# A change to a kernel

A Trainium2 kernel in raw Bass. Each change is traced through the code before it is run; then its result is given, and at the end why.

## The inputs

From the reference program:

~~~python
kernel_name = 'mk_conv_seq_d4_conv_nchw512_r2_53d69e'
~~~

The reference program's inputs, by name, type and shape:

~~~text
x: float32 [8, 256, 32, 32]
L0_conv_concepts: float32 [128, 32]
L0_conv_w_theta: float32 [32, 256]
L0_conv_w_phi: float32 [32, 256]
L0_conv_w_g: float32 [32, 256]
L0_conv_w_o: float32 [256, 32]
L0_conv_gamma_sa: float32 []
L0_conv_gamma_moca: float32 []
L1_conv_conv_w: float32 [10, 256]
L1_conv_conv_b: float32 [10]
L1_conv_lin1_w: float32 [40, 10]
L1_conv_lin2_w: float32 [10, 40]
L1_conv_gamma: float32 [1]
L2_conv_gn_scale: float32 [256]
L2_conv_gn_bias: float32 [256]
L2_conv_w_qkv: float32 [768, 256]
L2_conv_b_qkv: float32 [768]
L2_conv_w_proj: float32 [256, 256]
L2_conv_b_proj: float32 [256]
L3_conv_norm_w: float32 [256]
L3_conv_norm_b: float32 [256]
L3_conv_qkv_w: float32 [768, 256]
L3_conv_qkv_b: float32 [768]
L3_conv_proj_w: float32 [256, 256]
L3_conv_proj_b: float32 [256]
~~~

## The kernel

This version passes the check below. Parts that the changes do not touch are left out, as marked.

~~~python
from contextlib import ExitStack
import concourse.bass as bass
from concourse import mybir
B, C, N, P = 8, 256, 1024, 128
CT = C // P
HALF = 512
MT = N // P
D = 32
H = P // D
K = 10
STEPS = 2 * MT
EXPS = H * STEPS
SLOTS = 7
TILES_HALF = MT // 2
# ... lines 15 to 20 left out
NHEAD = C // D
# ... lines 22 to 24 left out
P_COLS = CT * C
W3_COLS = CT * 3 * C
PAIRS = 8
TOK = 8
# ... lines 29 to 31 left out
FRONT_UNITS = ((0,), (1,), (2,), (3,), (4,), (5, 6), (7,), ())
class Tally:
    def __init__(self):
        self.k = 0
    def add(self, n=1):
        self.k += n
        return self.k
    def now(self):
        return self.k
class Ring:
    def __init__(self):
        self.free, self.step = list(range(SLOTS)), []
    def place(self):
        if self.step:
            return self.step.pop(0)
        self.free.append(self.free.pop(0))
        return self.free[-1]
    def skip(self, n):
        for _ in range(n):
# ... lines 51 to 58 stand in the diff
            if not self.free:
                self.free.append(held.pop(0))
            self.step.append(self.free.pop(0))
            return self.step[-1]
        for _ in range(H):
            held.append(take())
        for job in jobs:
            for n in range(places(job, single)):
                slot = take()
                held.insert(2 * n + 1 if job[0] == "max" else len(held), slot)
        self.free += held
def places(job, single):
    if job[0] == "v":
        return 2 if single else 1
    return {"max": 2, "late": 2, "stats": 0, "negate": 0, "apply": 0, "reread": 0, "concepts": 4, "softmax": 0, "turn": 4,
            "classes": 2, "norms": 2, "pool": 0, "regate": 0, "write": 4}.get(job[0], 1)
def wait(eng, sem, value):
    if value > 0:
        eng.wait_ge(sem, value)
# ... lines 78 to 83 left out
    for half in range(2):
# ... lines 85 to 119 left out
ENTRY = ([(1, ("apply",))] + list(zip((2, 3, 5, 7, 8, 10, 11, 12), (("front", _n) for _n in range(UNITS))))
         + [(MT + 1, ("stats", 0, 2)), (MT + 3, ("stats", 1, 2)), (MT + 5, ("gn", 0, 2)), (MT + 7, ("gn", 1, 2))])
def after_jobs():
    jobs = window_jobs(nxt=False, side=[(3, ("spread", -1))] + list(zip(AFTER_AT, AFTER)))
# ... lines 124 to 137 left out
def program(nc, x, w_l0, w_o, w_o_t, concepts, concepts_t, gammas, conv_w, conv_wt, conv_b, lin1_t, lin2_t,
# ... lines 139 to 144 left out
    with ctx:
        def sb(name, shape, dt=f32):
            return ctx.enter_context(nc.sbuf_tensor(name, shape, dt))
        def sem(name):
            return ctx.enter_context(nc.semaphore(name))
# ... lines 150 to 179 left out
        WP_ALL = WREG2[:, 0:P_COLS + CT]
        WP = WP_ALL[:, 0:P_COLS].rearrange("p (t c) -> p t c", t=CT)
        BP = WP_ALL[:, P_COLS:P_COLS + CT]
# ... lines 183 to 192 left out
        MASKS = WREG2[0:TOK, P_COLS + 8 + C:P_COLS + 8 + C + P + 64]
        def exps(s, pair):
            return PR[:, (2 * s + pair) % 8, :]
# ... lines 196 to 203 left out
        M3 = sb("M3", [P, PAIRS * 4])
        R3 = sb("R3", [P, 2, PAIRS * 4])
        OT = ACC[:, :, :]
        MA = sb("MA", [TOK, P], bf16)
        MB = sb("MB", [TOK, HALF], bf16)
# ... lines 209 to 226 left out
        WO = sb("WO", [P, H, C])
# ... lines 228 to 269 left out
        RING_SUM, RING_LAST = 6, 5
        FRONT = RB[:, 0, :]
        CP = [SUM[:, C * n:C * n + C].rearrange("p (r j g) -> p r j g", r=PAIRS, j=4) for n in range(2)]
# ... lines 273 to 277 left out
        SC = [WO[:, n, :].rearrange("p (r j g) -> p r j g", r=PAIRS, j=4) for n in range(2)]
        PTK = WO[:, 2:4, :].rearrange("p s (h j g) -> p s h j g", h=NHEAD, j=4)
# ... lines 280 to 287 left out
        ring_free = sem("ring_free")
# ... lines 289 to 296 left out
        half_kept = sem("half_kept")
# ... lines 298 to 308 left out
        wqk_in = sem("wqk_in")
        wv_in = sem("wv_in")
        wp_in = sem("wp_in")
        gn_ready = sem("gn_ready")
        var_ready = sem("var_ready")
        pool_gn = sem("pool_gn")
        xn_ready = sem("xn_ready")
        y_ready = sem("y_ready")
        y_out = sem("y_out")
        w3_in = sem("w3_in")
        masks_in = sem("masks_in")
        masked = sem("masked")
        consts3 = sem("consts3")
        qk_full3 = sem("qk_full3")
        qk_kept3 = sem("qk_kept3")
        v_full3 = sem("v_full3")
        v_kept3 = sem("v_kept3")
        s_full3 = sem("s_full3")
        s_used3 = sem("s_used3")
        s_ready3 = sem("s_ready3")
        e_done3 = sem("e_done3")
        p_ready3 = sem("p_ready3")
        p_in3 = sem("p_in3")
        pv_pool3 = sem("pv_pool3")
        pv_dve3 = sem("pv_dve3")
        p_kept3 = sem("p_kept3")
        o_ready3 = sem("o_ready3")
        tr_done3 = sem("tr_done3")
        ot_done3 = sem("ot_done3")
        block = ctx.enter_context(nc.Block())
        def iteration(i, window):
            u = 2 * i + 2
            last = isinstance(i, int) and i == B - 1
            first = isinstance(i, int) and i == 0
            window(u, 0, window_jobs(post=not first, gn=True, ahead=int(first), trail=not first), i)
            window(u + 1, 1, window_jobs(nxt=not last, ahead=0 if last else 2, side=ENTRY if last else ()), i)
        TILES = MT * B
        P_DMAS = PAIRS
        def tokens(n):
            i = n % MT
            first = QUARTER * (i % 4) + P * (i // 4)
            return slice(first, first + P)
        def super_tile(ap, st):
# ... lines 352 to 357 stand in the diff
        def _(sp):
            def load(dst, src, s):
                sp.dma_start(dst, src).then_inc(s, 16)
            load(WL0[:, :, :], w_l0.rearrange("(t p) o -> p t o", p=P), w_first)
            for b in range(H):
                load(X[:, b], x_d[b], x_in[0])
            load(CST[:, :], consts, cst_in)
            load(GAM[:, :], gammas.broadcast_to([P, 3]), w_in)
            load(CON[:, :], concepts, w_in)
            sp.wait_ge(zeroed, 1)
            load(CWT[:, :, 0:K], conv_wt.rearrange("(t p) o -> p t o", p=P), w_in)
            load(L2T[:, 0:K], lin2_t, w_in)
            load(WON[:, :, :], w_o.rearrange("(t p) l -> p t l", p=P), w_in)
            for j in range(H):
                load(WOT[D * j:D * j + D, :], w_o_t, w_in)
                load(CONT[D * j:D * j + D, j, :], concepts_t, w_in)
                load(CW[D * j:D * j + K, :], conv_w, w_in)
                load(CB[D * j:D * j + K, :], conv_b, w_in)
                load(L1T[D * j:D * j + K, :], lin1_t, w_in)
            for b in range(H, B):
                load(X[:, b], x_d[b], x_in[1])
            for g in range(2):
                sp.wait_ge(x_final, g + 1)
                for b in range(H * g, H * g + H):
                    load(out_d[b], X[:, b], x_out)
                if g == 0:
                    sp.wait_ge(x_out, 16 * H)
                    load(XIN, out_d[0], xin_in)
                    load(WQK_ALL, qk_pack, wqk_in)
                    load(WV_ALL, v_pack, wv_in)
            def sp_iteration(i):
                first = i == 0
                wait(sp, xn_ready, CT * (i + 1))
                load(XIN, out_d[(i + 1) % B], xin_in)
                if first:
                    sp.wait_ge(x_out, 16 * B)
                    load(WP_ALL, p_pack, wp_in)
                    load(P3_ALL, p3_pack, w3_in)
                    load(W3_ALL, w3_pack, w3_in)
                    load(B3, b3_row.broadcast_to([2, C]), masks_in)
                    load(MASKS, masks, masks_in)
                else:
                    wait(sp, y_ready, i)
                    load(out_d[i - 1], XRES, y_out)
                wait(sp, y_out, 16 * i)
                load(XRES, out_d[i], xres_in)
            for i in range(B):
                sp_iteration(i)
            def load_xres(b):
                for t in range(CT):
                    load(XRES3[b % 2][t], out_d[b, :, t], xres_in)
            def next_xin(b):
                if b == 1:
                    sp.wait_ge(xn_ready, CT * (B + 1))
                else:
                    sp.wait_ge(v_full3, MT * (b - 1))
                load(xn3(b), out_d[b], xin_in)
            def share(b, st):
                S = 2 * b + st
                sp.wait_ge(p_ready3, S + 1)
# ... lines 418 to 426 stand in the diff
                    load(out_d[b, :, t], XRES3[b % 2][t], y_out)
            next_xin(1)
            for b in range(B):
# ... lines 430 to 439 stand in the diff
                if b < B - 2:
                    next_xin(b + 2)
                share(b, 0)
                if b > 1:
                    sp.wait_ge(y_out, 16 * (B + CT * (b - 1)))
                    load_xres(b)
                share(b, 1)
                if b > 0:
                    store(b - 1)
            store(B - 1)
            sp.wait_ge(y_out, 16 * (B + CT * B))
        @block.tensor
        def _(pe):
            ring = Ring()
            drained, exped, kept = Tally(), Tally(), Tally()
            held, flipped, kept_qk = {}, {}, {}
            pe_need = Tally()
            mm = nc.tensor.matmul
            def fill(reader, tally, back):
                slot = ring.place()
                if slot in held:
                    wait(pe, *held[slot])
                held[slot] = (reader, tally.now() - back)
                return RING[slot]
            def fill_until(reader, value):
                slot = ring.place()
                if slot in held:
                    wait(pe, *held[slot])
                held[slot] = (reader, value)
                return RING[slot]
            def bank():
                drained.add()
                return fill(ring_free, drained, 0)
            def all_read():
                wait(pe, ring_free, drained.now())
# ... lines 475 to 482 left out
            def qk_l0(g, which, half):
                placed_l0(g, which, half)
                kept_qk[g, which, half] = drained.now()
# ... lines 486 to 492 left out
            def max_scores(u, par, half, n):
                keys, t, pair = n // (2 * TILES_HALF), n // 2 % TILES_HALF, n % 2
                if n % (2 * TILES_HALF) == 0:
                    wait(pe, ring_free, max(kept_qk[u, 0, half], kept_qk[u, 1, keys]))
                first = HALF * half + P * t
                for h in (2 * pair, 2 * pair + 1):
# ... lines 499 to 501 left out
            def flip(u, half):
# ... lines 503 to 506 left out
                flipped[half] = drained.now()
            def scores(u, par, s):
                half, mt = s // MT, s % MT
                if mt == 0:
                    wait(pe, ring_free, max(kept_qk[u, 0, half], kept_qk[u, 1, 0], kept_qk[u, 1, 1]))
# ... lines 512 to 527 left out
                if mt == 0:
                    wait(pe, ring_free, flipped[half])
# ... lines 530 to 533 left out
            def values(u, par, s):
                half, mt = s // MT, s % MT
                if mt == 0:
                    wait(pe, half_kept, 2 * (2 * u + half) - 1)
# ... lines 538 to 545 left out
            def sums(n):
                kept.add(2)
                dst = fill(half_kept, kept, 0)
# ... lines 549 to 567 left out
            def qk_product(u, which, half, batch, unit):
# ... lines 569 to 576 left out
                kept_qk[u, which, half] = drained.now()
# ... lines 578 to 582 left out
            def output_product(o, half, batch):
                dst = bank()
                if o == 0:
                    pe.wait_ge(wp_in, 16)
                    wait(pe, norm_done, 2 * (2 * batch + 4) - 1 + half)
                for t in range(CT):
                    last = mm(dst, WP[:, t, P * o:P * o + P], OH[t][half],
                              start=(t == 0), stop=(t == CT - 1))
                last.then_inc(ring_full, 1)
# ... lines 592 to 594 left out
            def front_qk(b, unit):
                which, pair = unit // 4, unit % 4
# ... lines 597 to 606 left out
                for h in (2 * pair, 2 * pair + 1):
# ... lines 608 to 618 left out
            def first_values(n):
                dst = (AV[:, :], FRONT)[n % 2]
                if n == 0:
                    pe.wait_ge(consts3, 1)
                    pe.wait_ge(half_kept, 2 * (2 * (2 * B + 2)) - 1)
# ... lines 624 to 631 left out
            def window(u, par, jobs, i):
                for s in range(STEPS):
                    ring.begin(jobs[s], i is None)
# ... lines 635 to 637 left out
                    for job in jobs[s][:len(jobs[s]) - len(behind)] + [("values",)] + behind:
# ... lines 639 to 667 left out
                        elif job[0] == "post":
                            output_product(*job[1:], i - 1)
# ... lines 670 to 784 left out
            ring.reset()
# ... lines 786 to 795 left out
            ring.reset()
            for i in range(B):
                iteration(i, window)
            def scores3(b, st):
                pe.wait_ge(qk_kept3, 2 * UNITS * (b + 1))
                wait(pe, s_used3, 2 * b + st)
                for j in range(4):
                    mm(S4[:, j, :], MA[:, :], MB[:, :], start=True, stop=False, skip_group_check=True)
                for g in range(2 * PAIRS):
                    cg, pair = g % 2, g // 2
                    for j in range(4):
                        first = P * st + 2 * TOK * pair + TOK * cg
                        row = slice(D * j, D * j + D)
                        last = mm(S4[64 * cg:64 * cg + 64, j, 64 * pair:64 * pair + 64],
                                  QD[b % 2][row, first:first + TOK, :].rearrange("p t h -> p (t h)"),
                                  KD[b % 2][row, :, first:first + TOK],
                                  start=False, stop=True, skip_group_check=True)
                last.then_inc(s_full3, 1)
            def transpose3(n):
                pe.wait_ge(o_ready3, n + 1)
                wait(pe, ot_done3, n)
                pe.wait_ge(v_kept3, min(TILES, n + MT + 5))
                for t in range(CT):
                    last = nc.tensor.transpose(AV[:, P * t:P * t + P],
                                               O3[n % 2][:, P * t:P * t + P], IDENT)
                last.then_inc(tr_done3, 1)
            def project3(b, st, o):
                pe.wait_ge(ot_done3, MT * b + 4 * st + 4)
                dst = bank()
                for t in range(CT):
                    last = mm(quarters(dst), WP3[:, t, P * o:P * o + P], super_tile(OT[:, t, :], st),
                              start=(t == 0), stop=(t == CT - 1))
                last.then_inc(ring_full, 1)
            for reader, value in held.values():
                wait(pe, reader, value)
# ... lines 831 to 840 stand in the diff
                    if b < B - 1:
                        for unit in FRONT_UNITS[k]:
# ... lines 843 to 862 stand in the diff
        def _(act):
            cs = Tally()
            ring = Ring()
            def keep_values(u, par, half):
                wait(act, av_done, STEPS * u + MT * (half + 1))
                wait(act, norm_done, 2 * u + half)
                nc.scalar.activation(OH[par][half], AV[:, :], ACT.Copy).then_inc(half_kept, 1)
            def keep_sums(n):
                wait(act, half_done, n + 1)
                wait(act, norm_done, n)
                nc.scalar.activation(RC[:, :], RING[ring.place()], ACT.Copy).then_inc(half_kept, 1)
                wait(act, half_kept, 2 * n + 2)
                act.dma_start(R16[:, :],
                              RC[0:P:D, :].rearrange("h (p c) -> h p c", p=D)).then_inc(sums_in, 16)
            def return_inverse(n):
                wait(act, inverted, n + 1)
                act.dma_start(RC[0:P:D, :].rearrange("h (p c) -> h p c", p=D),
                              R16[:, :]).then_inc(inverse_in, 16)
            def apply3(batch):
                wait(act, pool_gn, 4 * (batch + 1))
                src = XIN if batch == B else xn3(batch - B)
                for t in range(CT):
                    nc.scalar.activation(xn3(batch - B)[:, t], src[:, t], ACT.Identity, bias=GB[:, t:t + 1],
                                         scale=GA[:, t:t + 1]).then_inc(xn_ready, 1)
            def keep_qk(b, unit, bank):
                which, pair = unit // 4, unit % 4
                act.wait_ge(qk_full3, UNITS * b + unit + 1)
                for h in (2 * pair, 2 * pair + 1):
# ... lines 891 to 898 left out
            def keep_v(b, i):
                n = MT * b + i
                act.wait_ge(v_full3, n + 1)
                wait(act, pv_pool3, n - 2 * MT + 1)
# ... lines 903 to 905 left out
            def window(u, par, jobs, i):
                early = par == 1 and i is None
                for s in range(STEPS):
                    ring.begin(jobs[s], i is None)
# ... lines 910 to 913 left out
                    for h in range(H):
                        pair, one = h // 2, h % 2
                        wait(act, st_full, EXPS * u + H * s + h + 1)
                        if one == 0:
                            prior = s - 4
                            wait(act, av_done, STEPS * u + prior + 1)
                            if prior % MT in POOL_TILES:
                                wait(act, pool_used, 2 * POOL_SUMS * (2 * u + prior // MT)
                                     + 2 * max(POOL_TILES.index(prior % MT) - 1, 0) + pair + 1)
                            else:
                                wait(act, half_done, 2 * u + prior // MT + 1)
                        nc.scalar.activation(exps(s, pair)[:, HALF * one:HALF * one + HALF],
                                             RING[ring.place()], ACT.Exp,
                                             scale=1.0 if i is None else float(D) ** -0.5
                                             ).then_inc(exp_done, 1)
                    for job in jobs[s]:
                        if job[0] == "sums":
                            keep_sums(2 * u - 1 + s // MT)
                        elif job[0] == "front":
                            keep_qk(0, job[1], RING[ring.place()])
                        elif job[0] == "apply":
                            apply3(B)
                        else:
                            ring.skip(places(job, i is None))
# ... lines 938 to 949 left out
                    act.wait_ge(cs_ready, cs.add())
                    nc.scalar.activation(NRM[g], NRM[g], ACT.Sqrt).then_inc(act_done, 1)
                elif stage[0] == "gates":
                    act.wait_ge(cs_ready, cs.add())
                    nc.scalar.activation(ZE[:, :], ZE[:, :], ACT.Sigmoid).then_inc(act_done, 1)
            act.wait_ge(cs_ready, cs.add())
            nc.scalar.activation(RWS[:, :], RW[:, :], ACT.Sqrt).then_inc(act_done, 1)
            window(0, 0, window_jobs(trail=False, single=True), None)
            window(1, 1, after_jobs(), None)
            keep_values(1, 1, 1)
            keep_sums(3)
            return_inverse(3)
            for stage in AFTER:
                after(1, stage)
            ring.reset()
            for i in range(B):
                iteration(i, window)
            def exp3(b, st):
# ... lines 968 to 973 stand in the diff
                nc.scalar.activation(CPV[st], PTK[:, st, POOL_HEADS:NHEAD], ACT.Copy).then_inc(p_kept3, 1)
            def keep_o(n):
                act.wait_ge(tr_done3, n + 1)
                nc.scalar.activation(OT[:, :, tokens(n)],
                                     AV[:, 0:C].rearrange("p (t q) -> p t q", t=CT),
                                     ACT.Copy).then_inc(ot_done3, 1)
            ring.only(RING_LAST)
            keep_values(2 * B + 1, 1, 1)
            keep_first(0, AV[:, :])
# ... lines 983 to 998 stand in the diff
                        for unit in FRONT_UNITS[k]:
                            keep_qk(b + 1, unit, FRONT)
                    if 0 <= n < TILES:
                        keep_o(n)
                    if b < B - 1:
                        keep_v(b + 1, k)
                    if b < B - 2 and k == (6 if b else 7):
                        apply3(B + b + 2)
        @block.gpsimd
        def _(pool):
            gn = Tally()
            def norm_factors(batch, scale, bias):
                wait(pool, var_ready, batch + 1)
                def link(ins):
                    ins.then_inc(pool_gn, 1)
                    wait(pool, pool_gn, gn.add())
                link(nc.gpsimd.tensor_tensor(RSTD[:, :], VE[:, :], MHALF[:, :], ALU.pow))
                link(nc.gpsimd.tensor_tensor(GA[:, :], RSTD[:, :], scale, ALU.mult))
# ... lines 1017 to 1024 left out
            def window(u, par, jobs, i):
                for s in range(STEPS):
                    half, mt = s // MT, s % MT
                    if mt in POOL_TILES[1:]:
                        rank = POOL_TILES.index(mt)
                        for pair in range(2):
                            wait(pool, exp_done, EXPS * u + H * s + 2 * pair + 2)
                            if rank == 1:
                                wait(pool, half_done, 2 * u + half)
                                so_far = exps(s - 1, pair)
                            else:
                                wait(pool, pool_used, 2 * POOL_SUMS * (2 * u + half) + 2 * (rank - 2)
                                           + pair + 1)
                                so_far = ACC[:, pair, :]
                            nc.gpsimd.tensor_tensor(ACC[:, pair, :], so_far, exps(s, pair),
                                                    ALU.add).then_inc(pool_used, 1)
                    if jobs and ("gn", 1, 1) in jobs[s]:
                        if i < B - 1:
                            norm_apply(i + 1)
                        else:
                            pool.wait_ge(w3_in, 16 * 2)
                            norm_factors(B, GNS3, GNB3)
            nc.gpsimd.memset(MHALF[:, :], -0.5)
            window(0, 0, None, None)
            window(1, 1, None, None)
            norm_apply(0)
            for i in range(B):
                iteration(i, window)
            def products(n):
                b, i = n // MT, n % MT
                st, j = i // 4, i % 4
                pool.wait_ge(p_in3, 16 * P_DMAS * (2 * b + st + 1))
                pool.wait_ge(v_kept3, n + 1)
                wait(pool, o_ready3, n - 1)
                heads = slice(0, POOL_HEADS)
                grid = [P, POOL_HEADS, D, NHEAD]
                nc.gpsimd.tensor_tensor(
                    PV[n % 2].rearrange("p (h d g) -> p h d g", h=NHEAD, d=D)[:, heads],
                    PTK[:, st, heads, j, :].unsqueeze(2).broadcast_to(grid),
                    VC[b % 2][i].rearrange("p (g d) -> p d g", d=D).unsqueeze(1).broadcast_to(grid),
                    ALU.mult).then_inc(pv_pool3, 1)
            norm_factors(B + 1, GNS3, GNB3)
            pool.wait_ge(av_done, STEPS * (2 * B + 2))
            for b in range(B + 1):
                for k in range(MT):
                    n = MT * b + k - 3
                    if b < B - 2 and k == (6 if b else 7):
                        norm_factors(B + b + 2, GNS3, GNB3)
                    if 0 <= n < TILES:
                        products(n)
        @block.vector
        def _(dve):
            ring = Ring()
            drained = Tally()
# ... lines 1079 to 1083 left out
            def bank():
                wait(dve, ring_full, drained.add())
                return RING[ring.place()]
            def own():
                dve.wait_ge(ring_free, drained.now())
            def split_qk(bias, which, half, par):
# ... lines 1090 to 1092 left out
                nc.vector.scalar_tensor_tensor(out=LO[par][:, which, cols], in0=src, scalar=bias,
                                               in1=HI[par][:, which, cols].bitcast(f32), op0=ALU.add,
                                               op1=ALU.subtract).then_inc(ring_free, 1)
            def keep_v(u, par, part, bias):
                src, n = bank(), 4
                wait(dve, av_done, STEPS * (u - 1))
                nc.vector.tensor_tensor(VT[par][:, n * part:n * part + n, :],
                                        src[:, 0:P * n].rearrange("p (m c) -> p m c", c=P),
                                        bias.unsqueeze(1).broadcast_to([P, n, P]),
                                        ALU.add).then_inc(ring_free, 1)
                own()
                dve.sem_inc(v_ready, 1)
            def keep_v_l0(u, part):
                nc.vector.tensor_copy(ENC[:, :], bank()).then_inc(ring_free, 1)
                keep_v(u, u, part, ZB[:, :])
            def row_max(half, n):
                keys, t, pair = n // (2 * TILES_HALF), n // 2 % TILES_HALF, n % 2
                for h in (2 * pair, 2 * pair + 1):
                    nc.vector.tensor_reduce(out=MX[:, h, t, keys:keys + 1], in_=bank(), op=ALU.max,
                                            axis=AX.X).then_inc(ring_free, 1)
# ... lines 1113 to 1116 left out
            def flip(half):
                src = bank()
                grid = [P, TILES_HALF, P]
                nc.vector.tensor_tensor(NMR[:, half, :].rearrange("p (t q) -> p t q", q=P),
                                        src[:, 0:P].unsqueeze(1).broadcast_to(grid),
                                        PICK.unsqueeze(2).broadcast_to(grid), ALU.mult).then_inc(ring_free, 1)
            def invert(n):
                wait(dve, half_kept, 2 * (n + 1))
                wait(dve, sums_in, 16 * (n + 1))
                nc.vector.reciprocal(R16[:, :], R16[:, :]).then_inc(inverted, 1)
            def normalise(par, half):
                nc.vector.tensor_tensor(OH[par][half], OH[par][half], bank(), ALU.mult).then_inc(ring_free, 1)
# ... lines 1129 to 1142 left out
            def group_stats(k, batch):
                src = bank()
                if k == 0:
                    mean, dev, square = src[:, 0:CT], src[:, CT:2 * CT], src[:, 2 * CT:3 * CT]
                    nc.vector.tensor_copy(MG[:, :], mean)
                    nc.vector.tensor_tensor(DEV[:, :], mean, MV[:, :, 0], ALU.subtract)
                    link(nc.vector.tensor_tensor(dev, mean, MV[:, :, 0], ALU.subtract))
                    link(nc.vector.tensor_tensor(square, dev, DEV[:, :], ALU.mult))
                    nc.vector.tensor_tensor(S2[:, :], square, MV[:, :, 1], ALU.add).then_inc(ring_free, 1)
                    own()
                    dve.sem_inc(gn_ready, 1)
                else:
                    nc.vector.tensor_scalar(VE[:, :], src[:, 0:CT], EPS, None, ALU.add).then_inc(ring_free, 1)
                    own()
                    dve.sem_inc(var_ready, 1)
            def residual(o, half, batch, bias):
                src = bank()
                cols = slice(HALF * half, HALF * half + HALF)
                if o == 0 and half == 0:
                    wait(dve, xres_in, 16 * (batch + 1))
                nc.vector.scalar_tensor_tensor(out=XRES[:, o, cols], in0=src, scalar=bias[:, o:o + 1],
                                               in1=XRES[:, o, cols], op0=ALU.add,
                                               op1=ALU.add).then_inc(ring_free, 1)
                if o == CT - 1 and half == 1:
                    own()
                    dve.sem_inc(y_ready, 1)
            def window(u, par, jobs, i):
                early = par == 1 and i is None
                for s in range(STEPS):
                    ring.begin(jobs[s], i is None)
                    ring.skip(H)
                    for job in jobs[s]:
                        if job[0] == "spread":
                            normalise(1 - par if job[1] else par, 1 if job[1] else 0)
                        elif job[0] in ("sums", "front", "apply"):
                            ring.skip(places(job, False))
# ... lines 1179 to 1193 left out
                        elif job[0] == "gn":
                            group_stats(job[1], i + job[2])
                        elif job[0] == "post":
                            residual(*job[1:], i - 1, BP)
                        else:
                            after(0, job)
                    if s == (2 if early else INVERT_AT) and ("sums",) in jobs[SUM_AT]:
                        invert(2 * u - 1)
                    if s == MT + INVERT_AT:
                        invert(2 * u)
# ... lines 1204 to 1206 left out
            def after(g, stage):
# ... lines 1208 to 1218 left out
                elif what == "encode":
                    nc.vector.tensor_copy(ENC[:, :], bank()).then_inc(ring_free, 1)
                elif what == "concepts":
                    for n in range(4):
                        src = bank().rearrange("p (j q) -> p j q", q=P)
                        link(nc.vector.tensor_reduce(out=CM4[:, n, :], in_=src, op=ALU.max, axis=AX.X))
                        nc.vector.tensor_tensor(E[g][:, H * n:H * n + H, :], src,
                                                CM4[:, n, :].unsqueeze(2).broadcast_to([P, H, P]),
                                                ALU.subtract).then_inc(ring_free, 1)
# ... lines 1228 to 1236 left out
                elif what == "turn":
                    for n in range(4):
                        nc.vector.tensor_copy(PT[g][:, :, P * n:P * n + P],
                                              bank().rearrange("p (j q) -> p j q", q=P)).then_inc(ring_free, 1)
                elif what == "mix":
                    nc.vector.tensor_scalar(LATC[g][:, HALF * half:HALF * half + HALF], bank(), GAM[:, 1:2], None,
                                            ALU.mult).then_inc(ring_free, 1)
                elif what == "classes":
                    for part in range(2):
# ... lines 1246 to 1248 left out
                        nc.vector.scalar_tensor_tensor(out=SQ[g][:, cols], in0=src, scalar=CB[:, :],
                                                       in1=OM[g][:, cols], op0=ALU.add,
                                                       op1=ALU.mult).then_inc(ring_free, 1)
                    own()
                    dve.sem_inc(pe_ready, 1)
                elif what == "norms":
                    for part in range(2):
                        nc.vector.tensor_copy(NRM[g][:, HALF * part:HALF * part + HALF],
                                              bank()).then_inc(ring_free, 1)
# ... lines 1258 to 1267 left out
                elif what == "hidden":
                    nc.vector.tensor_scalar(HID[:, :], bank()[0:4 * K, 0:H], 0.0, None,
                                            ALU.max).then_inc(ring_free, 1)
                elif what == "gates":
                    nc.vector.tensor_copy(ZE[:, :], bank()[:, 0:1]).then_inc(ring_free, 1)
# ... lines 1273 to 1279 left out
                elif what == "write":
                    t, part = stage[1] // 2, stage[1] % 2
                    for j in range(H):
                        xs = X[:, H * g + j, t, HALF * part:HALF * part + HALF]
                        nc.vector.tensor_tensor(xs, bank(), xs, ALU.add).then_inc(ring_free, 1)
# ... lines 1285 to 1287 left out
            def keep_weights():
                src = bank()
                nc.vector.tensor_scalar(GG[:, 0, :], src[:, 0:D], GAM[:, 0:1], None, ALU.mult)
                nc.vector.tensor_copy(GG[:, 1, :], src[:, D:2 * D]).then_inc(ring_free, 1)
            def prepare(jobs):
                for job in jobs:
                    if job[0] == "stats":
                        statistics(0)
                    elif job[0] == "gn":
                        group_stats(job[1], 0)
# ... lines 1298 to 1347 left out
            ring.reset()
            window(0, 0, window_jobs(trail=False, single=True), None)
            window(1, 1, after_jobs(), None)
            ring.skip(1)
            for stage in WRITES[:-1]:
                after(0, stage)
            invert(3)
# ... lines 1355 to 1360 left out
            ring.reset()
            for i in range(B):
                iteration(i, window)
                if i == 0:
# ... lines 1365 to 1367 left out
                    nc.vector.tensor_copy(MB[:, :].rearrange("p (r q) -> p r q", q=64),
                                          MASKS[:, P:P + 64].unsqueeze(1).broadcast_to([TOK, PAIRS, 64]))
# ... lines 1370 to 1377 left out
                                                        scalar=IDENT[TWO, 3 * D + 1:3 * D + 2],
                                                        in1=B3N, op0=ALU.mult, op1=ALU.add))
                    link(nc.vector.tensor_scalar(LB[TWO, P:P + C], B3N, -1.0, None, ALU.mult))
                    dve.sem_inc(consts3, 1)
            def step(ins):
                ins.then_inc(dve_step, 1)
                return steps.add()
            def centre(b, st):
                S, rows = 2 * b + st, CP[st].rearrange("p r j g -> p (r j) g")
                dve.wait_ge(s_full3, S + 1)
                scored = nc.vector.tensor_reduce(
                    out=CP[st].rearrange("p r j g -> p j r g"),
                    in_=S4[:, :, :].rearrange("p j (r g t) -> p j r g t", r=PAIRS, g=NHEAD),
                    op=ALU.max, axis=AX.X)
                scored.then_inc(s_used3, 1)
                dve.wait_ge(s_used3, S + 1)
                link(nc.vector.tensor_reduce(out=M3[:, :], in_=rows, op=ALU.max, axis=AX.X))
                nc.vector.tensor_tensor(rows, rows, M3[:, :].unsqueeze(2).broadcast_to([P, 4 * PAIRS, NHEAD]),
                                        ALU.subtract).then_inc(s_ready3, 1)
            def weigh(b, st):
                S, rows = 2 * b + st, CP[st].rearrange("p r j g -> p (r j) g")
                dve.wait_ge(e_done3, S + 1)
                wait(dve, p_in3, 16 * P_DMAS * (S - 1))
                link(nc.vector.tensor_reduce(out=R3[:, 0, :], in_=rows, op=ALU.add, axis=AX.X))
                link(nc.vector.reciprocal(R3[:, 1, :], R3[:, 0, :]))
                nc.vector.tensor_tensor(SC[st].rearrange("p r j g -> p (r j) g"), rows,
                                        R3[:, 1, :].unsqueeze(2).broadcast_to([P, 4 * PAIRS, NHEAD]),
                                        ALU.mult).then_inc(p_ready3, 1)
            def products(n):
                b, i = n // MT, n % MT
                st, j = i // 4, i % 4
                dve.wait_ge(p_kept3, 2 * b + st + 1)
                dve.wait_ge(v_kept3, n + 1)
                wait(dve, o_ready3, n - 1)
                heads = slice(POOL_HEADS, NHEAD)
                grid = [P, NHEAD - POOL_HEADS, D, NHEAD]
                nc.vector.tensor_tensor(
                    PV[n % 2].rearrange("p (h d g) -> p h d g", h=NHEAD, d=D)[:, heads],
                    CPV[st][:, :, j, :].unsqueeze(2).broadcast_to(grid),
                    VC[b % 2][i].rearrange("p (g d) -> p d g", d=D).unsqueeze(1).broadcast_to(grid),
                    ALU.mult).then_inc(pv_dve3, 1)
            def outputs(n):
                dve.wait_ge(pv_dve3, n + 1)
                dve.wait_ge(pv_pool3, n + 1)
                wait(dve, tr_done3, n - 1)
                nc.vector.tensor_reduce(out=O3[n % 2], in_=PV[n % 2].rearrange("p (c g) -> p c g", g=NHEAD),
                                        op=ALU.add, axis=AX.X).then_inc(o_ready3, 1)
            def residual3(b, st, o):
                src = bank()
                if st == 0 and o == 0:
                    dve.wait_ge(xres_in, 16 * (B + CT * max(b + 1, 2)))
                cols = super_tile(XRES3[b % 2][o], st)
                nc.vector.scalar_tensor_tensor(out=cols, in0=quarters(src), scalar=BP3[:, o:o + 1], in1=cols,
                                               op0=ALU.add, op1=ALU.add).then_inc(ring_free, 1)
                if st == 1 and o == CT - 1:
                    own()
                    dve.sem_inc(y_ready, 1)
# ... lines 1435 to 1441 stand in the diff
                for k in range(MT):
# ... lines 1443 to 1467 stand in the diff
    from concourse.bass_utils import run_bass_kernel_spmd
    a = {k: np.asarray(v) for k, v in inputs.items()}
    def column(v):
        return v.reshape(CT, P).T
    def rows(w):
        return w.T.reshape(CT, P, C).transpose(1, 0, 2)
    def heads(v):
        return np.tile(v.reshape(NHEAD, D).T, (4, 1))
    def packs(wq, wk, wv, wp, bq, bk, bv, bp, scale, bias):
        qk = np.stack([rows(wq).reshape(P, CT, 2, P), rows(wk).reshape(P, CT, 2, P)], axis=3)
        bqk = np.stack([column(bq), column(bk)], axis=2)
        return (np.concatenate([qk.reshape(P, -1), bqk.reshape(P, -1), column(scale), column(bias)], axis=1),
                np.concatenate([rows(wv).reshape(P, -1), np.broadcast_to(bv[None], (P, C))], axis=1),
                np.concatenate([rows(wp).reshape(P, -1), column(bp)], axis=1))
    w2 = a["L2_conv_w_qkv"].reshape(C // D, 3, D, C)
    b2 = a["L2_conv_b_qkv"].reshape(C // D, 3, D)
    p2 = packs(*(w2[:, n].reshape(C, C) for n in range(3)), a["L2_conv_w_proj"],
               *(b2[:, n].reshape(C) for n in range(3)), a["L2_conv_b_proj"],
               a["L2_conv_gn_scale"], a["L2_conv_gn_bias"])
# ... lines 1487 to 1492 left out
    arrays = {
# ... lines 1494 to 1514 left out
        "masks": np.concatenate([np.tile(np.repeat(np.eye(TOK), NHEAD, axis=1), (1, 2)),
                                 np.tile(-2.0 ** 100 * (1 - np.eye(TOK)), (1, NHEAD))],
# ... lines 1517 to 1529 left out
~~~

## The check

Each version is built for the chip and then run in the instruction-level simulator with its race detector on. The run must end, and the outputs must be finite and agree with the reference within bounds. A version can fail by a data race, a semaphore race, a deadlock, NaN or inf, wrong values, a read of memory that it has not written, or a refusal by the build. The simulator fills memory that was never written with NaN and refuses most reads of bytes that still belong to an earlier tile.

## Change 1, to the kernel above

~~~diff
--- before.py
+++ after.py
@@ -51,8 +51,8 @@
             self.place()
     def reset(self):
         self.free = list(range(SLOTS))
-    def only(self, slot):
-        self.free = [slot]
+    def only(self, *slots):
+        self.free = list(slots)
     def begin(self, jobs, single):
         held = []
         def take():
@@ -352,6 +352,9 @@
             return ap.rearrange("p (j u) -> p j u", u=QUARTER)[:, :, P * st:P * st + P]
         def xn3(b):
             return X[:, 0] if b % 2 else XN
+        def share_pair(st, pair):
+            return (PTK[2 * TOK * pair:2 * TOK * pair + 2 * TOK, st].rearrange("t h j g -> t (h j g)"),
+                    SC[st][:, pair].rearrange("p j g -> p (j g)"))
         def quarters(ap):
             return ap.rearrange("p (j u) -> p j u", u=P)
         @block.sync
@@ -418,9 +421,8 @@
                 if b > 0:
                     sp.wait_ge(pv_pool3, MT * (b - 1) + 4 * st + 4)
                     sp.wait_ge(p_kept3, 2 * (b - 1) + st + 1)
-                for pair in range(PAIRS):
-                    load(PTK[2 * TOK * pair:2 * TOK * pair + 2 * TOK, st].rearrange("t h j g -> t (h j g)"),
-                         SC[st][:, pair].rearrange("p j g -> p (j g)"), p_in3)
+                for pair in range(0, PAIRS, 1 if b == 0 else 2):
+                    load(*share_pair(st, pair), p_in3)
             def store(b):
                 sp.wait_ge(y_ready, B + b + 1)
                 for t in range(CT):
@@ -430,10 +432,10 @@
                 if b == 0:
                     share(0, 0)
                     next_xin(2)
+                    share(0, 1)
                     sp.wait_ge(y_ready, B)
                     load_xres(1)
                     load(out_d[B - 1], XRES, y_out)
-                    share(0, 1)
                     sp.wait_ge(y_out, 16 * B)
                     load_xres(0)
                     continue
@@ -831,10 +833,12 @@
             pe.wait_ge(masked, 1)
             scores3(0, 0)
             for n in range(MT // 2):
+                if n == 3:
+                    scores3(0, 1)
                 first_values(n)
             ring.only(RING_LAST)
             sums(2 * (2 * B + 1) + 1)
-            pe.wait_ge(half_kept, 2 * (2 * (2 * B + 2)))
+            posted = 0
             for b in range(B + 1):
                 for k in range(MT):
                     n = MT * b + k - 5
@@ -843,20 +847,25 @@
                             front_qk(b + 1, unit)
                     if b == 0 and k == 2:
                         spread(2 * (2 * B + 1) + 1)
-                    if b == 0 and k == 4:
-                        for half in range(2):
-                            for o in range(CT):
-                                output_product(o, half, B - 1)
                     if 0 <= n < TILES:
                         transpose3(n)
                     if b > 0 and k in (1, 2, 5, 6):
                         project3(b - 1, k // 4, 0 if k in (1, 5) else 1)
                     if b < B - 2 and k in ((3, 4) if b else (5, 6)):
                         group_sums(k - (3 if b else 5), B + b + 2)
-                    if b < B and k == 3:
+                    if b == 0 and k == 5:
+                        ring.only(0, 1, 2, 3)
+                        wait(pe, s_used3, 2)
+                        for half in range(2):
+                            for o in range(CT):
+                                output_product(o, half, B - 1)
+                        posted = drained.now()
+                        ring.only(RING_LAST)
+                    if 0 < b < B and k == 3:
                         scores3(b, 1)
                     if b < B - 1:
                         if k == 7:
+                            wait(pe, ring_free, posted)
                             scores3(b + 1, 0)
                         front_v(b + 1, k)
         @block.scalar
@@ -968,6 +977,11 @@
                 act.wait_ge(s_ready3, 2 * b + st + 1)
                 nc.scalar.activation(CP[st], CP[st], ACT.Exp,
                                      scale=float(D) ** -0.5).then_inc(e_done3, 1)
+            def share(b, st):
+                act.wait_ge(p_ready3, 2 * b + st + 1)
+                wait(act, pv_pool3, MT * (b - 1) + 4 * st + 4)
+                for pair in range(1, PAIRS, 2):
+                    act.dma_start(*share_pair(st, pair)).then_inc(p_in3, 16)
             def keep_p(b, st):
                 act.wait_ge(p_in3, 16 * P_DMAS * (2 * b + st + 1))
                 wait(act, pv_dve3, MT * b + 4 * st)
@@ -983,16 +997,19 @@
             exp3(0, 0)
             keep_first(1, FRONT)
             keep_first(2, AV[:, :])
+            apply3(B + 1)
             keep_first(3, FRONT)
+            exp3(0, 1)
             keep_sums(2 * (2 * B + 1) + 1)
-            apply3(B + 1)
+            keep_p(0, 0)
             return_inverse(2 * (2 * B + 1) + 1)
-            keep_p(0, 0)
             for b in range(B + 1):
                 for k in range(MT):
                     n = MT * b + k - 5
-                    if b < B and k in (1, 5) and (b, k) != (0, 1):
+                    if 0 < b < B and k in (1, 5):
                         exp3(b, k // 4)
+                    if 0 < b < B and k in (2, 6):
+                        share(b, k // 4)
                     if b < B and k in (3, 7) and (b, k) != (0, 3):
                         keep_p(b, k // 4)
                     if b < B - 1:
@@ -1435,7 +1452,8 @@
             ring.only(RING_LAST)
             centre(0, 0)
             weigh(0, 0)
-            invert(2 * (2 * B + 1) + 1)
+            centre(0, 1)
+            weigh(0, 1)
             dve.wait_ge(av_done, STEPS * (2 * B + 2))
             dve.wait_ge(pool_used, 2 * POOL_SUMS * 2 * (2 * B + 2))
             for b in range(B + 1):
@@ -1443,25 +1461,31 @@
                     n = MT * b + k - 4
                     if b > 0 and k in (2, 3, 6, 7):
                         residual3(b - 1, k // 4, 0 if k in (2, 6) else 1)
-                    if b == 0 and k in (4, 5):
-                        for o in range(CT):
-                            residual(o, k - 4, B - 1, BP)
                     if 0 < b < B - 2 and k in (4, 5):
                         group_stats(k - 4, B + b + 2)
-                    if b < B and k in (1, 5) and (b, k) != (0, 1):
-                        weigh(b, k // 4)
                     if 0 <= n < TILES:
                         outputs(n)
                     if 0 <= n + 1 < TILES:
                         products(n + 1)
-                    if b < B and k in (0, 4) and (b, k) != (0, 0):
+                    if 0 < b < B and k in (1, 5):
+                        weigh(b, k // 4)
+                    if 0 < b < B and k in (0, 4):
                         centre(b, k // 4)
                     if b < B - 2 and k == (2 if b else 4):
                         statistics(B + b + 2)
                     if b == 0 and k == 3:
+                        invert(2 * (2 * B + 1) + 1)
+                    if b == 0 and k == 4:
                         normalise(1, 1)
+                    if b == 0 and k == 5:
+                        group_stats(0, B + 2)
+                        ring.only(0, 1, 2, 3)
                     if b == 0 and k in (5, 6):
-                        group_stats(k - 5, B + 2)
+                        for o in range(CT):
+                            residual(o, k - 5, B - 1, BP)
+                    if b == 0 and k == 6:
+                        ring.only(RING_LAST)
+                        group_stats(1, B + 2)
 def kernel(**inputs):
     import numpy as np
     import concourse.bacc as bacc
~~~

### Trace

1. Hunks in order.
 - `Ring.only` takes several slots.
 - `share_pair` names the PTK/SC views of one pair.
 - SP `share` issues 8 DMAs for b=0 and 4 (even pairs) otherwise.
 - SP `share(0, 1)` moves ahead of `sp.wait_ge(y_ready, B)`.
 - PE: `scores3(0,1)` enters the first-values loop at n=3. The `half_kept` wait goes. The four output products move from k=4 to k=5, onto slots 0 to 3, and `posted` is awaited at k=7.
 - ACT gains `share` for odd pairs. `apply3(B+1)`, `exp3(0,1)` and `keep_p(0,0)` move earlier.
 - DVE: `centre(0,1)` and `weigh(0,1)` come before the loop. `invert` moves to k=3, `weigh` and `centre` follow `products`, and the residuals move to k=5 and 6 on slots 0 to 3.

2. Ring pairing in b=0. PE order: spread (k=2, slot 5), group_sums 0 (k=5, slot 5), four output products on 0,1,2,3 (half 0 o 0,1; half 1 o 0,1), group_sums 1 (k=6, slot 5). DVE order: normalise (k=4, slot 5), group_stats 0 (k=5, slot 5), `ring.only(0, 1, 2, 3)`, residuals half 0 on 0,1; at k=6 residuals half 1 on 2,3; `ring.only(RING_LAST)`, group_stats 1 on 5. Slots and `drained` counts agree one for one. `only` copies the tuple to a list, so `place` rotates from slot 0.

3. Do slots 0 to 3 collide with S4? The bank layout is left out. If they are S4's banks, the hand-over needs two directions. Before the products, `wait(pe, s_used3, 2)` covers both b=0 reductions. After them, `posted` holds the count through the fourth product, and `wait(pe, ring_free, posted)` precedes `scores3(1,0)` at k=7. Between k=5 and k=7 no scores are issued, since the loop calls `scores3` only at k=3 and k=7. The products use `start=(t == 0)` and the mask matmuls `start=True`, so the has_written bits are renewed, as the Trainium skill's PSUM page requires of a group's first matmul.

4. The removed `half_kept` wait. Slot 5 was filled by `sums`, leaving `held[5] = (half_kept, kept)`. The next use, spread at k=2, goes through `fill` and waits on that. The old wait also implied that ACT had passed `keep_first(3)`, hence that FRONT was free for `front_qk(1,0)`. The waits inside `front_qk` are left out, so this cannot be closed from print. `transpose3` carries its own: n=0 needs v_kept3 13, reached through `keep_v(1,4)`.

5. Start-up cycle? DVE `centre(0,0)` gives s_used3=1, `weigh(0,0)` needs `exp3(0,0)`. PE issues `scores3(0,1)` with s_used3>=1 before `first_values(3)`. ACT does `keep_first(2)`, `apply3(B+1)`, `keep_first(3)`, `exp3(0,1)`. `apply3` needs pool_gn 4*(B+2), which Pool's `norm_factors(B + 1, ...)` gives before its av_done wait, from the `("gn", 1, 2)` statistics of the last window. SP: share(0,0), `next_xin(2)` on v_full3 8, then share(0,1) on p_ready3 2. Nothing here waits on a later item.

6. Cycle through inversion? ACT `keep_p(0,0)` needs p_in3 128 and comes before `return_inverse`. DVE at k=3 runs `products(0)`, needing p_kept3 1, then `invert`. ACT then returns the inverse, PE spreads, DVE normalises at k=4, and PE's products at k=5 see norm_done 35 and 36. At k=5 `transpose3(0)` needs o_ready3 1, from DVE k=4. `keep_p(0,1)` at ACT k=7 needs pv_dve3 4, from DVE `products(3)` at k=6. DVE `products(4)` at k=7 then has p_kept3 2. Pool at k=7 needs var_ready B+3, raised at DVE k=6. All progress.

7. Middle trip b=3. DVE k=0: outputs(20), products(21), centre. k=1: outputs(21) needs tr_done3 20, whose last transpose (19) is at PE k=0; then weigh(3,0). ACT k=1 exp3, k=2 share with pv_pool3 20, k=3 keep_p. SP reaches share(3,0) without needing y_ready 12. For st=1, ACT k=6 waits pv_pool3 24; Pool's products(23) is at its k=2. At b=7 the same pattern holds; at b=8 the `b < B` guards stop it.

8. Does p_in3, now raised from two queues, let shares mix? For b>=1, weigh(b,1) at k=5 follows products(8b) at k=3, which waits p_kept3 2b+1, and that needs all 8 DMAs of share(b,0). weigh(b,0) at k=1 follows products(8(b-1)+4), which waits p_kept3 2b. So p_ready3 for share S comes only after share S-1 has fully landed. The two queues never mix shares. ACT's missing p_kept3 wait before overwriting PTK closes by the same chain: p_ready3 comes from DVE after products that waited p_kept3.

9. For b=0 that chain is missing. weigh(0,1) waits `16 * P_DMAS * (S - 1)` = 0, and v_full3 8 and p_ready3 2 say nothing of share(0,0) landing. Sixteen SP DMAs can be in flight on p_in3 while ACT and Pool wait for 128. The DMA page warns that completion is not FIFO per issuing engine, so on silicon later increments could fill the count. The question is whether the check faults it.
 The printed passing code has a similar case on SP. `load_xres(2)` and `load_xres(3)` both raise xres_in. load_xres(3) is gated by store(1) and p_ready3 7 among others, while residual3(2) waits for the lower total afterwards. That version passes, which suggests that same-queue increments are taken as ordered, without proving it. The b=0 branch keeps all eight on one queue.

10. Earlier first writes. SC[1] and PTK st=1 are WO[:,1] and WO[:,3]; CP[1] is SUM[:,256:512]. They are now written before PE's last `sums` must have finished. CP[0] was already written at that point, so a full-width read of SUM by `sums` would have failed before. Other aliases of WO are left out. WAR on SC[0] by weigh(1,0) (S=2) needs p_in3 128, and products(4) has already required both shares.

11. SP's y order: `load(out_d[B - 1], XRES, y_out)` still follows y_ready B, and load_xres(0) follows y_out 16*B. residual(0,0) waits xres_in 16*B, unchanged. The ACT DMAs have the partitions and dtypes of the SP ones, and ACT may issue plain copies.

12. Weighing: counters, slots and order close on the printed lines. The riskiest new access is share(0,1) in flight beside share(0,0) on p_in3, a semaphore race if same-queue completions are held unordered; only the single SP queue argues for it. Next is FRONT after the dropped wait, with its line unseen. Both are possible rather than certain. For the new S4 use, `wait(pe, ring_free, posted)` closes it. The forecast is a pass, with moderate confidence.

Verdict before the run: it passes the check (chance of passing: 66 in 100).

### Result

The version failed with a semaphore race.

~~~text
SemaphoreRace: SP (I-167) increments semaphore 152:p_in3 from 128 to 144 and is not ordered after Pool (I-20904)'s wait for it >= 128, which can be met by SP (I-156) (incremented it to 16), SP (I-157) (incremented it to 32), SP (I-158) (incremented it to 48), SP (I-159) (incremented it to 64), SP (I-160) (incremented it to 80), SP (I-161) (incremented it to 96), SP (I-162) (incremented it to 112), SP (I-163) (incremented it to 128) and also by SP (I-157) (incremented it to 32), SP (I-158) (incremented it to 48), SP (I-159) (incremented it to 64), SP (I-160) (incremented it to 80), SP (I-161) (incremented it to 96), SP (I-162) (incremented it to 112), SP (I-163) (incremented it to 128) and this update: on hardware the wait may pass after either.
~~~

## Trying a fix

Step 9 found this fault: SP I-156 to I-163 are `share(0, 0)`, I-167 is the first DMA of `share(0, 1)`, and Pool's I-20904 is the wait for 128 in `products(0)`. SP must itself wait for `p_in3` 128 between the two shares.

~~~diff
--- before.py
+++ after.py
@@ -433,4 +433,5 @@
                     share(0, 0)
                     next_xin(2)
+                    sp.wait_ge(p_in3, 16 * P_DMAS)
                     share(0, 1)
                     sp.wait_ge(y_ready, B)
~~~

The new wait orders all eight increments of `share(0, 1)` after those that make 128, which serves the waits of Pool, ACT and DVE alike. Later shares are ordered through `keep_p`, `p_kept3` and `weigh`. SP waits only for DMAs it has already issued, so no cycle arises. The remaining risk is a second fault hidden by this one, chiefly FRONT after the dropped `half_kept` wait, whose guarding lines are left out. Chance of passing: 80 in 100.

The patched version failed with a data race.

~~~text
PsumBankConflict: PSUM bank conflict (core 0): Activation WRITE(SUM) and the earlier DVE READ(SUM) both use PSUM bank 7, partitions 0-31, and nothing orders them: the earlier instruction is DVE instruction #1799 and engine Activation is only synchronized with DVE instructions through #1796. Two engines may not access one 2048-byte PSUM bank within the same 32-partition quadrant at the same time, reads included and whether or not their bytes overlap (here partitions 0-127 on DVE and 0-127 on Activation): the bank is one single-ported RAM per partition and the hardware does not arbitrate. On trn2 the NEFF runs to completion and NRT reports TRAINIUM_NC_ERROR_TYPE_PSUM_COLLISION (NRT_EXEC_COMPLETED_WITH_ERR, code 1004), a colliding read can return corrupted data and a colliding Activation or DVE write is mostly dropped; measured for every pairing of a PE write, an Activation read or write and a DVE read or write in one block, clean across quadrants and across banks. Order the two with a semaphore wait, or put them on different banks. (neuron-cc's scheduler fences such pairs, in a pass co
~~~

### A second try, on top of the first

The first fault is gone; the one it hid now shows. The message, whose end is cut, sets Activation's write of SUM against DVE #1799. `CP` lies in SUM; `CPV` likely does too, though its line is left out. Then #1796 is likely the subtract of `centre(0, 1)`, which frees `exp3(0, 1)`, and #1797 to #1799 are the reduce, reciprocal and multiply of `weigh(0, 1)`. The change runs those before `products(0)`, so `keep_p(0, 0)` can write beside them. It needs `p_ready3` 2. The same slip recurs for b above 0: at k 1 and 5 `products` now precedes `weigh`, reading `CPV` while `exp3` writes. A wait for `pv_dve3` MT * b + k - 2 orders that and keeps the new DVE order.

~~~diff
--- before.py
+++ after.py
@@ -1003,4 +1003,5 @@
             exp3(0, 1)
             keep_sums(2 * (2 * B + 1) + 1)
+            act.wait_ge(p_ready3, 2)
             keep_p(0, 0)
             return_inverse(2 * (2 * B + 1) + 1)
@@ -1009,4 +1010,5 @@
                     n = MT * b + k - 5
                     if 0 < b < B and k in (1, 5):
+                        wait(act, pv_dve3, MT * b + k - 2)
                         exp3(b, k // 4)
                     if 0 < b < B and k in (2, 6):
~~~

`weigh(0, 1)` needs only `exp3(0, 1)`, which ACT has issued, so waiting for `p_ready3` 2 closes no cycle. At k=1 the count 8b - 1 ends with `products(8b - 2)`, at k=5 8b + 3 ends with `products(8b + 2)`; both precede the `weigh` that awaits `exp3`, and their transposes were issued one k earlier. The place of `CPV` is inferred, and the guard of FRONT after the dropped `half_kept` wait stays unseen. Chance of passing: 77 in 100.

The patched version passed the check.

The pass confirms that both reported faults are gone. The two new ACT waits were not tested apart, so the run does not show that the one before `exp3`, which answers no reported fault, was needed. The place of `CPV` was guessed at a left-out line; the patched version was not run on a chip. "SP must itself wait" is too strong: a second semaphore for `share(0, 1)` would serve. The patch gives up the flight of both first shares together, and that of `exp3` beside `products`.

## Why change 1 failed

For DMAs that raise one semaphore, a wait on a count not yet known to be reached is safe against a later increment only if that increment is ordered after the wait or after the increments it counted. The Trainium skill's DMA page gives the ground: DMAs in flight on one semaphore can fill each other's count. `y_ready` B supplied the order before, since DVE raised it after `outputs(0)` had waited for `pv_pool3` 1. The page reports stale reads on trn2, so `products(0)` or `keep_p(0, 0)` may read PTK too early on a chip.

The second fault has another rule: two engines may not use one PSUM bank and quadrant at once, even at different columns. Before the change, `products(0)` waited for `p_kept3` 1 ahead of `centre(0, 1)` and `weigh(0, 1)`, so `keep_p(0, 0)` had finished. The Trainium skill's PSUM page reports wrong reads for such a collision, so a chip could be harmed there too. This kernel was not run on a chip.

The trace in hindsight. Step 9 reached the first fault and talked itself out of it. It leaned on "That version passes, which suggests that same-queue increments are taken as ordered", which inferred a rule from another semaphore, `xres_in`, without establishing why that one passes. A DMA's packets may be spread over engines, and nothing is ordered across those.

The printed code was enough. `share(0, 1)` had stood behind `sp.wait_ge(y_ready, B)`, and the trace never asked what that wait ordered; step 11 checked it for `y_out` and XRES alone. Step 12 called the race merely possible and forecast a pass; its claim that "counters, slots and order close on the printed lines" is false for the order of `p_in3`.

The second fault went unseen. Step 6 followed `keep_p(0, 0)` for deadlock, and step 10 looked at SUM for PE's `sums`; neither asked what DVE does in SUM while ACT writes. Step 7 listed `exp3` and `weigh(3,0)` at k=1 without asking whether `products`, now ahead of `weigh`, reads the bank that `exp3` writes. That needed the place of `CPV`, which is left out, so it could be suspected from print but not settled. The suspicion about FRONT after the dropped `half_kept` wait is not borne out: the patched version does not restore that wait, and it passed the simulator.

To carry over. When a batch of DMAs is issued earlier on a semaphore that an earlier batch still uses, find the wait that it used to stand behind, and check that its increments still follow the waits for the earlier count or the increments those waits counted. Sharing one issuing queue does not supply that order. When steps of two engines change places, check each PSUM bank they share as well as each buffer.
